# A change to a kernel

A Trainium2 kernel in Tile. Each change is traced through the code before it is run; then its result is given, and at the end why.

## The kernel

This version passes the check below.

~~~python
from contextlib import ExitStack
import concourse.bass as bass
import concourse.tile as tile
from concourse import mybir
from concourse._compat import with_exitstack
from concourse.masks import make_identity
F32 = mybir.dt.float32
AF = mybir.ActivationFunctionType
ALU = mybir.AluOpType
AX = mybir.AxisListType
PSUM = bass.MemoryType.PSUM
DRAM = bass.MemoryType.DRAM
P = 128
EPS = 1e-5
SLOPE = 0.01
BIG = 1e16
FMAX = 3.4028234663852886e38
@with_exitstack
def kernel_body(
    ctx: ExitStack,
    tc: tile.TileContext,
    x: bass.AP,
    adj: bass.AP,
    w0: bass.AP,
    b0: bass.AP,
    src_proj: bass.AP,
    trg_proj: bass.AP,
    wks: bass.AP,
    wqs: bass.AP,
    wvs: bass.AP,
    wo: bass.AP,
    out: bass.AP,
):
    nc = tc.nc
    N, DM = x.shape
    H, D = src_proj.shape[1:]
    HD = H * D
    NB = N // P
    KC = DM // P
    HC = HD // P
    HG = H // 2
    GW = HG * D
    RPT = P // H
    assert DM == 512 and HD == 512 and N % 2048 == 0
    const = ctx.enter_context(tc.tile_pool(name="const", bufs=1))
    dram = ctx.enter_context(tc.tile_pool(name="dram", bufs=1, space=DRAM))
    ident = const.tile([P, P], F32, name="ident")
    make_identity(nc, ident)
    eps = const.tile([P, 1], F32, name="eps")
    nc.gpsimd.memset(eps, EPS)
    d1_d = dram.tile([P, NB, HD], F32, name="d1_d")
    trg_d = dram.tile([NB * H, P], F32, name="trg_d")
    x1_d = dram.tile([N, DM], F32, name="x1_d")
    q_d = dram.tile([P, HC, N], F32, name="q_d")
    def normed(pool, xt):
        stats = pool.tile([P, 6], F32, name="stats")
        nc.vector.bn_stats(stats, xt)
        mv = pool.tile([P, 2], F32, name="mv")
        nc.vector.bn_aggr(mv, stats)
        rstd = pool.tile([P, 1], F32, name="rstd")
        nc.scalar.activation(rstd, mv[:, 1:2], AF.Sqrt, bias=eps)
        nc.vector.reciprocal(rstd, rstd)
        hn = pool.tile([P, DM], F32, name="hn")
        nc.vector.tensor_scalar(hn, xt, mv[:, 0:1], rstd, ALU.subtract, ALU.mult)
        return hn
    l0 = ExitStack()
    keep = l0.enter_context(tc.tile_pool(name="l0keep", bufs=1))
    src = keep.tile([P, NB, H], F32, name="src")
    with tc.tile_pool(name="p0c", bufs=1) as pc, tc.tile_pool(name="p0", bufs=3) as pw, tc.tile_pool(
        name="p0t", bufs=3, space=PSUM
    ) as pst, tc.tile_pool(name="p0m", bufs=3, space=PSUM) as psm:
        wn = pc.tile([P, HC, DM], F32, name="wn")
        nc.sync.dma_start(wn, w0.rearrange("(c p) i -> p c i", p=P))
        bb = pc.tile([P, HD], F32, name="bb")
        nc.sync.dma_start(bb, b0.partition_broadcast(P))
        proj = pc.tile([P, 2, HD], F32, name="proj")
        nc.sync.dma_start(proj[:, 0, :], src_proj.rearrange("x h d -> (x h d)").partition_broadcast(P))
        nc.sync.dma_start(proj[:, 1, :], trg_proj.rearrange("x h d -> (x h d)").partition_broadcast(P))
        trg = pc.tile([P, NB, H], F32, name="trg")
        wt = pc.tile([P, KC, HD], F32, name="wt")
        for kc in range(KC):
            tp = pst.tile([P, 512], F32, tag="tp", name="wtp")
            for c in range(HC):
                nc.tensor.transpose(tp[:, bass.ts(c, P)], wn[:, c, bass.ts(kc, P)], ident)
            nc.vector.tensor_copy(wt[:, kc, :], tp)
        for rb in range(NB):
            xt = pw.tile([P, DM], F32, name="xt")
            nc.sync.dma_start(xt, x[bass.ts(rb, P), :])
            hn = normed(pw, xt)
            tp = pst.tile([P, 512], F32, tag="tp", name="htp")
            for kc in range(KC):
                nc.tensor.transpose(tp[:, bass.ts(kc, P)], hn[:, bass.ts(kc, P)], ident)
            hT = pw.tile([P, DM], F32, name="hT")
            nc.scalar.activation(hT, tp, AF.Relu)
            mp = psm.tile([P, HD], F32, name="mp")
            for kc in range(KC):
                nc.tensor.matmul(
                    mp, lhsT=hT[:, bass.ts(kc, P)], rhs=wt[:, kc, :],
                    start=(kc == 0), stop=(kc == KC - 1),
                )
            d1 = pw.tile([P, HD], F32, name="d1")
            nc.vector.tensor_add(d1, mp, bb)
            nc.sync.dma_start(d1_d[:, rb, :], d1)
            pr = pw.tile([P, 2, HD], F32, name="pr")
            for s in range(2):
                nc.gpsimd.tensor_mul(pr[:, s, :], d1, proj[:, s, :])
            for s, dst in ((0, src), (1, trg)):
                nc.vector.tensor_reduce(
                    dst[:, rb, :], pr[:, s, :].rearrange("p (h d) -> p h d", d=D), AX.X, ALU.add
                )
        trg_rows = trg.rearrange("p rb h -> p (rb h)")
        for k in range(NB // RPT):
            tp = pst.tile([P, 512], F32, tag="tp", name="ttp")
            nc.tensor.transpose(tp[:, :P], trg_rows[:, bass.ts(k, P)], ident)
            tt = pw.tile([P, P], F32, name="tt")
            nc.vector.tensor_copy(tt, tp[:, :P])
            nc.sync.dma_start(trg_d[bass.ts(k, P), :], tt)
    HALF = N // 2
    with tc.tile_pool(name="a0k", bufs=1) as pk, tc.tile_pool(name="a0a", bufs=4) as pa, tc.tile_pool(
        name="a0t", bufs=5
    ) as pt, tc.tile_pool(name="a0p", bufs=3) as pp, tc.tile_pool(name="a0s", bufs=3) as psb, tc.tile_pool(
        name="a0tr", bufs=3, space=PSUM
    ) as ptr, tc.tile_pool(name="a0o", bufs=2, space=PSUM) as po:
        def scores0(trg_b, adj_rows, src_col):
            ts_, nm2, sm2 = [], psb.tile([P, 2], F32, name="nm2"), psb.tile([P, 2], F32, name="sm2")
            for f in range(2):
                t = pt.tile([P, HALF], F32, name="t")
                nc.scalar.activation(t, trg_b[:, bass.ts(f, HALF)], AF.Identity, bias=src_col)
                nc.vector.scalar_tensor_tensor(t, t, SLOPE, t, ALU.mult, ALU.max)
                nc.vector.tensor_tensor_reduce(
                    out=t, in0=t, in1=adj_rows[f], scale=-1.0, scalar=FMAX,
                    op0=ALU.add, op1=ALU.min, accum_out=nm2[:, f : f + 1],
                )
                ts_.append(t)
            nm = psb.tile([P, 1], F32, name="nm")
            nc.vector.tensor_reduce(nm, nm2, AX.X, ALU.min)
            for f in range(2):
                nc.scalar.activation(
                    ts_[f], ts_[f], AF.Exp, bias=nm, scale=-1.0, accum_out=sm2[:, f : f + 1]
                )
            return ts_, sm2
        def gather0(g, rb, hh, xt, v, ts_, sm2):
            o = po.tile([P, D], F32, name="o")
            nq = N // 1024
            for q in range(nq):
                tr = ptr.tile([P, 1024], F32, name="tr")
                per = nq // 2
                for j in range(8):
                    nc.tensor.transpose(
                        tr[:, bass.ts(j, P)],
                        ts_[q // per][:, bass.ds((q % per) * 1024 + j * P, P)], ident,
                    )
                pT = pp.tile([P, 1024], F32, name="pT")
                if q % 4 == 3:
                    nc.vector.tensor_copy(pT, tr)
                else:
                    nc.scalar.copy(pT, tr)
                for j in range(8):
                    mb = q * 8 + j
                    nc.tensor.matmul(
                        o, lhsT=pT[:, bass.ts(j, P)], rhs=v[:, mb, bass.ts(hh, D)],
                        start=(mb == 0), stop=(mb == NB - 1),
                    )
            den = psb.tile([P, 1], F32, name="den")
            nc.vector.tensor_reduce(den, sm2, AX.X, ALU.add)
            nc.vector.reciprocal(den, den)
            cols = xt[:, bass.ts(hh, D)]
            nc.vector.scalar_tensor_tensor(cols, o, den, cols, ALU.mult, ALU.add)
            if hh == HG - 1:
                nc.sync.dma_start(x1_d[bass.ts(rb, P), bass.ts(g, GW)], xt)
        pending = None
        for g in range(2):
            trg_b = []
            v = pk.tile([P, NB, GW], F32, name="v")
            for hh in range(HG):
                tb = pk.tile([P, N], F32, tag=f"tb{hh}", name=f"tb{hh}")
                nc.sync.dma_start(
                    tb.rearrange("p (rb n) -> p rb n", n=P),
                    trg_d.rearrange("(rb h) n -> h rb n", h=H)[g * HG + hh].partition_broadcast(P),
                )
                trg_b.append(tb)
            nc.sync.dma_start(v, d1_d[:, :, bass.ts(g, GW)])
            for rb in range(NB):
                halves = []
                for f in range(2):
                    a = pa.tile([P, HALF], F32, name="a")
                    nc.sync.dma_start(a, adj[bass.ts(rb, P), bass.ts(f, HALF)])
                    halves.append(a)
                xt = psb.tile([P, GW], F32, name="xt")
                nc.sync.dma_start(xt, x[bass.ts(rb, P), bass.ts(g, GW)])
                for hh in range(HG):
                    ts_, sm2 = scores0(trg_b[hh], halves, src[:, rb, g * HG + hh : g * HG + hh + 1])
                    if pending is not None:
                        gather0(*pending)
                    pending = (g, rb, hh, xt, v, ts_, sm2)
        gather0(*pending)
    l0.close()
    kv = ctx.enter_context(tc.tile_pool(name="kv", bufs=1))
    kT = kv.tile([P, HC, N], F32, name="kT")
    vv = kv.tile([P, NB, HD], F32, name="vv")
    with tc.tile_pool(name="p2c", bufs=1) as pc, tc.tile_pool(name="p2", bufs=2) as pw, tc.tile_pool(
        name="p2b", bufs=2
    ) as pb, tc.tile_pool(name="p2t", bufs=3, space=PSUM) as pst, tc.tile_pool(
        name="p2m", bufs=4, space=PSUM
    ) as psm:
        ws = []
        for nm_, w in (("wk", wks), ("wq", wqs), ("wv", wvs)):
            wt = pc.tile([P, KC, HD], F32, name=nm_)
            for h in range(H):
                nc.scalar.dma_start(
                    wt[:, :, bass.ts(h, D)], w[h].rearrange("(kc p) d -> p kc d", p=P)
                )
            ws.append(wt)
        wk, wq, wv = ws
        for nb in range(N // 512):
            hT = pb.tile([P, KC, 512], F32, name="hT")
            for j in range(4):
                rb = nb * 4 + j
                xt = pw.tile([P, DM], F32, name="xt")
                nc.sync.dma_start(xt, x1_d[bass.ts(rb, P), :])
                hn = normed(pw, xt)
                tp = pst.tile([P, KC, P], F32, name="tp")
                for kc in range(KC):
                    nc.tensor.transpose(tp[:, kc, :], hn[:, bass.ts(kc, P)], ident)
                nc.scalar.activation(hT[:, :, bass.ts(j, P)], tp, AF.Relu)
            qs = pb.tile([P, HC, 512], F32, name="qs")
            for c in range(HC):
                for w, kind in ((wk, 0), (wq, 1)):
                    mp = psm.tile([P, 512], F32, tag="mp", name="mp")
                    for kc in range(KC):
                        nc.tensor.matmul(
                            mp, lhsT=w[:, kc, bass.ts(c, P)], rhs=hT[:, kc, :],
                            start=(kc == 0), stop=(kc == KC - 1),
                        )
                    if kind == 0:
                        nc.vector.tensor_copy(kT[:, c, bass.ts(nb, 512)], mp)
                    else:
                        nc.scalar.mul(qs[:, c, :], mp, -1.0 / D**0.5)
            nc.sync.dma_start(q_d[:, :, bass.ts(nb, 512)], qs)
            for j in range(4):
                mp = psm.tile([P, 512], F32, tag="mp", name="mpv")
                for kc in range(KC):
                    nc.tensor.matmul(
                        mp, lhsT=hT[:, kc, bass.ts(j, P)], rhs=wv[:, kc, :],
                        start=(kc == 0), stop=(kc == KC - 1),
                    )
                nc.vector.tensor_copy(vv[:, nb * 4 + j, :], mp)
    CH = 1024
    NCH = N // CH
    with tc.tile_pool(name="a1k", bufs=1) as pk, tc.tile_pool(name="a1a", bufs=NCH + 1) as pa, tc.tile_pool(
        name="a1t", bufs=2 * NCH
    ) as pt, tc.tile_pool(name="a1p", bufs=3) as pp, tc.tile_pool(name="a1q", bufs=2) as pq, tc.tile_pool(
        name="a1x", bufs=1
    ) as px, tc.tile_pool(name="a1s", bufs=3) as psb, tc.tile_pool(
        name="a1sc", bufs=2, space=PSUM
    ) as psc, tc.tile_pool(name="a1tr", bufs=2, space=PSUM) as ptr, tc.tile_pool(
        name="a1o", bufs=2, space=PSUM
    ) as po:
        wot = pk.tile([P, HC, DM], F32, name="wot")
        nc.scalar.dma_start(wot, wo.rearrange("h d o -> (h d) o").rearrange("(c p) o -> p c o", p=P))
        def penalties(rb):
            pen = []
            for c in range(NCH):
                a = pa.tile([P, CH], F32, name="a")
                nc.sync.dma_start(a, adj[bass.ts(rb, P), bass.ts(c, CH)])
                if rb * P // CH == c:
                    diag = a[:, bass.ds(rb * P - c * CH, P)]
                    nc.vector.tensor_max(diag, diag, ident)
                nc.vector.tensor_scalar_max(a, a, 0.0)
                nc.gpsimd.tensor_scalar(a, a, -1.0, -BIG, ALU.add, ALU.mult)
                pen.append(a)
            return pen
        def scores1(qT, pen, h):
            c0, r0 = h // 2, (h % 2) * D
            ts_ = []
            nm4 = psb.tile([P, NCH], F32, name="nm4")
            sm4 = psb.tile([P, NCH], F32, name="sm4")
            for c in range(NCH):
                sc = psc.tile([P, CH], F32, name="sc")
                for j in range(CH // 512):
                    nc.tensor.matmul(
                        sc[:, bass.ts(j, 512)],
                        lhsT=qT[r0 : r0 + D, c0, :],
                        rhs=kT[r0 : r0 + D, c0, bass.ds(c * CH + j * 512, 512)],
                        start=True, stop=True,
                    )
                t = pt.tile([P, CH], F32, name="t")
                nc.vector.tensor_tensor_reduce(
                    out=t, in0=sc, in1=pen[c], scale=1.0, scalar=FMAX,
                    op0=ALU.add, op1=ALU.min, accum_out=nm4[:, c : c + 1],
                )
                ts_.append(t)
            nm = psb.tile([P, 1], F32, name="nm")
            nc.vector.tensor_reduce(nm, nm4, AX.X, ALU.min)
            for c in range(NCH):
                nc.scalar.activation(
                    ts_[c], ts_[c], AF.Exp, bias=nm, scale=-1.0, accum_out=sm4[:, c : c + 1]
                )
            return ts_, sm4
        def gather1(att, h, ts_, sm4):
            o = po.tile([P, 512], F32, tag="o", name="o")
            for q in range(N // 512):
                tr = ptr.tile([P, 512], F32, tag="tr", name="tr")
                for j in range(4):
                    nc.tensor.transpose(
                        tr[:, bass.ts(j, P)], ts_[q // 2][:, bass.ds((q % 2) * 512 + j * P, P)], ident
                    )
                pT = pp.tile([P, 512], F32, name="pT")
                if q % 2:
                    nc.vector.tensor_copy(pT, tr)
                else:
                    nc.scalar.copy(pT, tr)
                for j in range(4):
                    mb = q * 4 + j
                    nc.tensor.matmul(
                        o[:, :D], lhsT=pT[:, bass.ts(j, P)], rhs=vv[:, mb, bass.ts(h, D)],
                        start=(mb == 0), stop=(mb == NB - 1),
                    )
            den = psb.tile([P, 1], F32, name="den")
            nc.vector.tensor_reduce(den, sm4, AX.X, ALU.add)
            nc.vector.reciprocal(den, den)
            nc.vector.tensor_scalar_mul(att[:, bass.ts(h, D)], o[:, :D], den)
        def project(rb, att):
            xt = px.tile([P, DM], F32, name="xt")
            nc.sync.dma_start(xt, x1_d[bass.ts(rb, P), :])
            tr = ptr.tile([P, 512], F32, tag="tr", name="atr")
            for c in range(HC):
                nc.tensor.transpose(tr[:, bass.ts(c, P)], att[:, bass.ts(c, P)], ident)
            aT = px.tile([P, HD], F32, name="aT")
            nc.scalar.copy(aT, tr)
            o = po.tile([P, 512], F32, tag="o", name="oo")
            for c in range(HC):
                nc.tensor.matmul(
                    o, lhsT=aT[:, bass.ts(c, P)], rhs=wot[:, c, :], start=(c == 0), stop=(c == HC - 1)
                )
            nc.vector.tensor_add(xt, xt, o)
            nc.sync.dma_start(out[bass.ts(rb, P), :], xt)
        pending = done = None
        for rb in range(NB):
            qT = pq.tile([P, HC, P], F32, name="qT")
            nc.sync.dma_start(qT, q_d[:, :, bass.ts(rb, P)])
            pen = penalties(rb)
            att = pq.tile([P, HD], F32, name="att")
            for h in range(H):
                ts_, sm4 = scores1(qT, pen, h)
                if pending is not None:
                    gather1(*pending[1:])
                    if done is not None:
                        project(*done)
                        done = None
                    if h == 0:
                        done = pending[:2]
                pending = (rb, att, h, ts_, sm4)
        gather1(*pending[1:])
        if done is not None:
            project(*done)
        project(*pending[:2])
_INS = [
    "x", "adj", "L0_gnn_W", "L0_gnn_b", "L0_gnn_src_proj", "L0_gnn_trg_proj",
    "L1_gnn_Wks", "L1_gnn_Wqs", "L1_gnn_Wvs", "L1_gnn_Wo",
]
def kernel(**inputs):
    import numpy as _np
    import concourse.bacc as _bacc
    import concourse.tile as _tile
    from concourse import mybir as _mybir
    from concourse.bass_utils import run_bass_kernel_spmd as _run
    nc = _bacc.Bacc("TRN2", target_bir_lowering=False, num_devices=1)
    arrays, args = {}, []
    for name in _INS:
        a = _np.ascontiguousarray(inputs[name])
        arrays[f"in_{name}_dram"] = a
        args.append(nc.dram_tensor(f"in_{name}_dram", a.shape, _mybir.dt.from_np(a.dtype), kind="ExternalInput").ap())
    shape = tuple(inputs["x"].shape)
    args.append(nc.dram_tensor("out_0_dram", shape, F32, kind="ExternalOutput").ap())
    with _tile.TileContext(nc) as tc:
        kernel_body(tc, *args)
    r = _run(nc, [arrays], core_ids=[0])
    return r.results[0]["out_0_dram"]
~~~

## The check

Each version is built for the chip and then run in the instruction-level simulator with its race detector on. The run must end, and the outputs must be finite and agree with the reference within bounds. A version can fail by a data race, a semaphore race, a deadlock, NaN or inf, wrong values, a read of memory that it has not written, or a refusal by the build. The simulator fills memory that was never written with NaN and refuses most reads of bytes that still belong to an earlier tile. Tile gives a tile its slot at its first write; tiles of one tag take their slots in the order in which the code first writes them, while other ready work may be reordered; a deadlock over slots is found when the kernel is built. The race detector takes semaphore waits and drains, with what follows from them, as order. Queue order serves between TensorE's matmuls and transposes, except in the row-tile case below; on another engine it does not order a compute instruction's write after an earlier compute instruction's read, whatever the distance. It also counts as data races, when nothing orders them, two engines on one PSUM bank and 32-partition quadrant, reads included; two matmuls from different row tiles of one tiling mode into one bank and quadrant; and two Pool instructions in which different Q7 cores both read or both write the same 16 partitions, the cores being counted from each operand's start partition. A wait on an engine's compute instruction covers its earlier compute instructions. Most reads of SBUF or PSUM bytes last written under another tensor's name are refused, padding included.

## Change 1, to the kernel above

~~~diff
--- before.py
+++ after.py
@@ -195,9 +195,9 @@
                     pending = (g, rb, hh, xt, v, ts_, sm2)
         gather0(*pending)
     l0.close()
-    kv = ctx.enter_context(tc.tile_pool(name="kv", bufs=1))
-    kT = kv.tile([P, HC, N], F32, name="kT")
-    vv = kv.tile([P, NB, HD], F32, name="vv")
+    k_d = dram.tile([P, HC, N], F32, name="k_d")
+    v_d = dram.tile([P, NB, HD], F32, name="v_d")
+    att_d = dram.tile([N, HD], F32, name="att_d")
     with tc.tile_pool(name="p2c", bufs=1) as pc, tc.tile_pool(name="p2", bufs=2) as pw, tc.tile_pool(
         name="p2b", bufs=2
     ) as pb, tc.tile_pool(name="p2t", bufs=3, space=PSUM) as pst, tc.tile_pool(
@@ -224,6 +224,7 @@
                     nc.tensor.transpose(tp[:, kc, :], hn[:, bass.ts(kc, P)], ident)
                 nc.scalar.activation(hT[:, :, bass.ts(j, P)], tp, AF.Relu)
             qs = pb.tile([P, HC, 512], F32, name="qs")
+            ks = pb.tile([P, HC, 512], F32, name="ks")
             for c in range(HC):
                 for w, kind in ((wk, 0), (wq, 1)):
                     mp = psm.tile([P, 512], F32, tag="mp", name="mp")
@@ -233,10 +234,12 @@
                             start=(kc == 0), stop=(kc == KC - 1),
                         )
                     if kind == 0:
-                        nc.vector.tensor_copy(kT[:, c, bass.ts(nb, 512)], mp)
+                        nc.vector.tensor_copy(ks[:, c, :], mp)
                     else:
                         nc.scalar.mul(qs[:, c, :], mp, -1.0 / D**0.5)
             nc.sync.dma_start(q_d[:, :, bass.ts(nb, 512)], qs)
+            nc.sync.dma_start(k_d[:, :, bass.ts(nb, 512)], ks)
+            vs = pb.tile([P, 4, HD], F32, name="vs")
             for j in range(4):
                 mp = psm.tile([P, 512], F32, tag="mp", name="mpv")
                 for kc in range(KC):
@@ -244,117 +247,216 @@
                         mp, lhsT=hT[:, kc, bass.ts(j, P)], rhs=wv[:, kc, :],
                         start=(kc == 0), stop=(kc == KC - 1),
                     )
-                nc.vector.tensor_copy(vv[:, nb * 4 + j, :], mp)
+                nc.vector.tensor_copy(vs[:, j, :], mp)
+            nc.sync.dma_start(v_d[:, bass.ts(nb, 4), :], vs)
     CH = 1024
     NCH = N // CH
-    with tc.tile_pool(name="a1k", bufs=1) as pk, tc.tile_pool(name="a1a", bufs=NCH + 1) as pa, tc.tile_pool(
-        name="a1t", bufs=2 * NCH
-    ) as pt, tc.tile_pool(name="a1p", bufs=3) as pp, tc.tile_pool(name="a1q", bufs=2) as pq, tc.tile_pool(
-        name="a1x", bufs=1
-    ) as px, tc.tile_pool(name="a1s", bufs=3) as psb, tc.tile_pool(
-        name="a1sc", bufs=2, space=PSUM
-    ) as psc, tc.tile_pool(name="a1tr", bufs=2, space=PSUM) as ptr, tc.tile_pool(
-        name="a1o", bufs=2, space=PSUM
+    GR = 2
+    NG = NB // GR
+    STEPS = GR * NCH
+    MB = NB // STEPS
+    LEAD = STEPS + 1
+    PR = 2 * D
+    with tc.tile_pool(name="a1w", bufs=1) as pk, tc.tile_pool(name="a1kv", bufs=NCH + 1) as pkv, tc.tile_pool(
+        name="a1a", bufs=9
+    ) as pa, tc.tile_pool(name="a1t", bufs=24) as pt, tc.tile_pool(name="a1p", bufs=7) as pp, tc.tile_pool(
+        name="a1q", bufs=3
+    ) as pq, tc.tile_pool(name="a1x", bufs=1) as px, tc.tile_pool(name="a1s", bufs=12) as psb, tc.tile_pool(
+        name="a1sc", bufs=3, space=PSUM
+    ) as psc, tc.tile_pool(name="a1tr", bufs=4, space=PSUM) as ptr, tc.tile_pool(
+        name="a1o", bufs=1, space=PSUM
     ) as po:
         wot = pk.tile([P, HC, DM], F32, name="wot")
         nc.scalar.dma_start(wot, wo.rearrange("h d o -> (h d) o").rearrange("(c p) o -> p c o", p=P))
-        def penalties(rb):
-            pen = []
-            for c in range(NCH):
-                a = pa.tile([P, CH], F32, name="a")
-                nc.sync.dma_start(a, adj[bass.ts(rb, P), bass.ts(c, CH)])
-                if rb * P // CH == c:
-                    diag = a[:, bass.ds(rb * P - c * CH, P)]
-                    nc.vector.tensor_max(diag, diag, ident)
-                nc.vector.tensor_scalar_max(a, a, 0.0)
-                nc.gpsimd.tensor_scalar(a, a, -1.0, -BIG, ALU.add, ALU.mult)
-                pen.append(a)
-            return pen
-        def scores1(qT, pen, h):
-            c0, r0 = h // 2, (h % 2) * D
-            ts_ = []
-            nm4 = psb.tile([P, NCH], F32, name="nm4")
-            sm4 = psb.tile([P, NCH], F32, name="sm4")
-            for c in range(NCH):
-                sc = psc.tile([P, CH], F32, name="sc")
-                for j in range(CH // 512):
+        class Group:
+            def __init__(self, c, g):
+                self.c, self.g = c, g
+                self.t = {}
+                self.nm = {}
+                self.sm = {}
+                self.pT = {}
+        kv = {}
+        def load_pair(c):
+            ks, vs = [], []
+            for q in range(NCH):
+                k = pkv.tile([P, CH], F32, name="kc")
+                nc.sync.dma_start(k, k_d[:, c, bass.ts(q, CH)])
+                ks.append(k)
+            for q in range(NCH):
+                v = pkv.tile([P, CH // P, PR], F32, name="vc")
+                nc.sync.dma_start(v, v_d[:, bass.ts(q, CH // P), bass.ts(c, PR)])
+                vs.append(v)
+            kv[c] = ks, vs
+        def load_group(G):
+            if G.g == 0:
+                load_pair(G.c)
+            G.q = pq.tile([P, GR * P], F32, name="q")
+            nc.sync.dma_start(G.q, q_d[:, G.c, bass.ts(G.g, GR * P)])
+        def penalty(G, r, q):
+            rb = G.g * GR + r
+            a = pa.tile([P, CH], F32, name="a")
+            nc.sync.dma_start(a, adj[bass.ts(rb, P), bass.ts(q, CH)])
+            if rb * P // CH == q:
+                diag = a[:, bass.ds(rb * P - q * CH, P)]
+                nc.gpsimd.tensor_scalar(diag, diag, 0.0, None, ALU.max)
+                nc.vector.tensor_max(diag, diag, ident)
+            nc.gpsimd.tensor_scalar(a, a, 0.0, -1.0, ALU.max, ALU.add)
+            nc.gpsimd.tensor_scalar(a, a, -BIG, None, ALU.mult)
+            return a
+        def scores(G, r, q, half):
+            if half == 0:
+                G.t[r, q] = [pt.tile([P, CH], F32, name="t") for _ in range(2)]
+                if q == 0:
+                    G.nm[r] = [psb.tile([P, 2 * NCH], F32, name="nm8") for _ in range(2)]
+            ks = kv[G.c][0]
+            sc = [psc.tile([P, 512], F32, name="sc") for _ in range(2)]
+            for h in range(2):
+                nc.tensor.matmul(
+                    sc[h],
+                    lhsT=G.q[h * D : (h + 1) * D, bass.ts(r, P)],
+                    rhs=ks[q][h * D : (h + 1) * D, bass.ts(half, 512)],
+                    start=True, stop=True,
+                )
+            return sc
+        def masked(G, r, q, half, sc, a):
+            for h in range(2):
+                cols = bass.ts(half, 512)
+                nc.vector.tensor_tensor_reduce(
+                    out=G.t[r, q][h][:, cols], in0=sc[h], in1=a[:, cols], scale=1.0, scalar=FMAX,
+                    op0=ALU.add, op1=ALU.min, accum_out=G.nm[r][h][:, 2 * q + half : 2 * q + half + 1],
+                )
+        def smallest(G, r):
+            for h in range(2):
+                nm = psb.tile([P, 1], F32, name="nm")
+                nc.vector.tensor_reduce(nm, G.nm[r][h], AX.X, ALU.min)
+                G.nm[r, h] = nm
+                G.sm[r, h] = psb.tile([P, NCH], F32, name="sm4")
+        def exps(G, r, q):
+            for h in range(2):
+                t = G.t[r, q][h]
+                nc.scalar.activation(
+                    t, t, AF.Exp, bias=G.nm[r, h], scale=-1.0, accum_out=G.sm[r, h][:, q : q + 1]
+                )
+        def turned(G, i):
+            trs = []
+            for b in range(MB):
+                mb = i * MB + b
+                q, at = mb * P // CH, mb * P % CH
+                tr = ptr.tile([P, 512], F32, tag="tr", name="tr")
+                for h in range(2):
+                    for r in range(GR):
+                        nc.tensor.transpose(
+                            tr[:, bass.ts(h * GR + r, P)], G.t[r, q][h][:, bass.ds(at, P)], ident
+                        )
+                trs.append(tr)
+            return trs
+        def taken(G, i, trs, b):
+            pT = pp.tile([P, 512], F32, name="pT")
+            if b == MB - 1:
+                nc.vector.tensor_copy(pT, trs[b])
+            else:
+                nc.scalar.copy(pT, trs[b])
+            G.pT[i, b] = pT
+        def weighted(G, i):
+            vs = kv[G.c][1]
+            if i == 0:
+                G.o = po.tile([P, GR * P], F32, name="o")
+            for b in range(MB):
+                mb = i * MB + b
+                q, at = mb * P // CH, mb % (CH // P)
+                pT = G.pT.pop((i, b))
+                for h in range(2):
                     nc.tensor.matmul(
-                        sc[:, bass.ts(j, 512)],
-                        lhsT=qT[r0 : r0 + D, c0, :],
-                        rhs=kT[r0 : r0 + D, c0, bass.ds(c * CH + j * 512, 512)],
-                        start=True, stop=True,
-                    )
-                t = pt.tile([P, CH], F32, name="t")
-                nc.vector.tensor_tensor_reduce(
-                    out=t, in0=sc, in1=pen[c], scale=1.0, scalar=FMAX,
-                    op0=ALU.add, op1=ALU.min, accum_out=nm4[:, c : c + 1],
-                )
-                ts_.append(t)
-            nm = psb.tile([P, 1], F32, name="nm")
-            nc.vector.tensor_reduce(nm, nm4, AX.X, ALU.min)
-            for c in range(NCH):
-                nc.scalar.activation(
-                    ts_[c], ts_[c], AF.Exp, bias=nm, scale=-1.0, accum_out=sm4[:, c : c + 1]
-                )
-            return ts_, sm4
-        def gather1(att, h, ts_, sm4):
-            o = po.tile([P, 512], F32, tag="o", name="o")
-            for q in range(N // 512):
-                tr = ptr.tile([P, 512], F32, tag="tr", name="tr")
-                for j in range(4):
-                    nc.tensor.transpose(
-                        tr[:, bass.ts(j, P)], ts_[q // 2][:, bass.ds((q % 2) * 512 + j * P, P)], ident
-                    )
-                pT = pp.tile([P, 512], F32, name="pT")
-                if q % 2:
-                    nc.vector.tensor_copy(pT, tr)
-                else:
-                    nc.scalar.copy(pT, tr)
-                for j in range(4):
-                    mb = q * 4 + j
-                    nc.tensor.matmul(
-                        o[:, :D], lhsT=pT[:, bass.ts(j, P)], rhs=vv[:, mb, bass.ts(h, D)],
+                        G.o[h * D : (h + 1) * D, :],
+                        lhsT=vs[q][:, at, bass.ts(h, D)],
+                        rhs=pT[:, bass.ts(h, GR * P)],
                         start=(mb == 0), stop=(mb == NB - 1),
                     )
-            den = psb.tile([P, 1], F32, name="den")
-            nc.vector.tensor_reduce(den, sm4, AX.X, ALU.add)
+        def finish(G):
+            oT = px.tile([P, GR * P], F32, name="oT")
+            nc.scalar.copy(oT, G.o)
+            den = psb.tile([P, GR, 2], F32, name="den")
+            for r in range(GR):
+                for h in range(2):
+                    nc.vector.tensor_reduce(den[:, r, h : h + 1], G.sm[r, h], AX.X, ALU.add)
             nc.vector.reciprocal(den, den)
-            nc.vector.tensor_scalar_mul(att[:, bass.ts(h, D)], o[:, :D], den)
-        def project(rb, att):
+            back = ptr.tile([P, 512], F32, tag="tr", name="back")
+            for r in range(GR):
+                nc.tensor.transpose(back[:, bass.ts(r, P)], oT[:, bass.ts(r, P)], ident)
+            att = px.tile([P, GR, PR], F32, name="att")
+            for r in range(GR):
+                for h in range(2):
+                    nc.vector.tensor_scalar_mul(
+                        att[:, r, bass.ts(h, D)], back[:, bass.ds(r * P + h * D, D)], den[:, r, h : h + 1]
+                    )
+            nc.sync.dma_start(
+                att_d[bass.ts(G.g, GR * P), bass.ts(G.c, PR)].rearrange("(r p) d -> p r d", p=P), att
+            )
+        def project(rb):
             xt = px.tile([P, DM], F32, name="xt")
             nc.sync.dma_start(xt, x1_d[bass.ts(rb, P), :])
+            at = px.tile([P, HD], F32, name="at")
+            nc.sync.dma_start(at, att_d[bass.ts(rb, P), :])
             tr = ptr.tile([P, 512], F32, tag="tr", name="atr")
             for c in range(HC):
-                nc.tensor.transpose(tr[:, bass.ts(c, P)], att[:, bass.ts(c, P)], ident)
+                nc.tensor.transpose(tr[:, bass.ts(c, P)], at[:, bass.ts(c, P)], ident)
             aT = px.tile([P, HD], F32, name="aT")
             nc.scalar.copy(aT, tr)
-            o = po.tile([P, 512], F32, tag="o", name="oo")
+            o = ptr.tile([P, 512], F32, tag="tr", name="oo")
             for c in range(HC):
                 nc.tensor.matmul(
                     o, lhsT=aT[:, bass.ts(c, P)], rhs=wot[:, c, :], start=(c == 0), stop=(c == HC - 1)
                 )
             nc.vector.tensor_add(xt, xt, o)
             nc.sync.dma_start(out[bass.ts(rb, P), :], xt)
-        pending = done = None
-        for rb in range(NB):
-            qT = pq.tile([P, HC, P], F32, name="qT")
-            nc.sync.dma_start(qT, q_d[:, :, bass.ts(rb, P)])
-            pen = penalties(rb)
-            att = pq.tile([P, HD], F32, name="att")
-            for h in range(H):
-                ts_, sm4 = scores1(qT, pen, h)
-                if pending is not None:
-                    gather1(*pending[1:])
-                    if done is not None:
-                        project(*done)
-                        done = None
-                    if h == 0:
-                        done = pending[:2]
-                pending = (rb, att, h, ts_, sm4)
-        gather1(*pending[1:])
-        if done is not None:
-            project(*done)
-        project(*pending[:2])
+        groups = [Group(c, g) for c in range(HC) for g in range(NG)]
+        with tc.manual_schedule():
+            pens = {}
+            def prefetch(n):
+                if n < len(groups) * STEPS:
+                    G, k = groups[n // STEPS], n % STEPS
+                    if k == 0:
+                        load_group(G)
+                    pens[n] = penalty(G, k // NCH, k % NCH)
+            AHEAD = 5
+            for n in range(AHEAD):
+                prefetch(n)
+            for s in range(len(groups) * STEPS + LEAD + 1):
+                prefetch(s + AHEAD)
+                make = s < len(groups) * STEPS
+                if make:
+                    G, k = groups[s // STEPS], s % STEPS
+                    r, q = k // NCH, k % NCH
+                n = s - LEAD
+                turn = 0 <= n < len(groups) * STEPS
+                if turn:
+                    T, i = groups[n // STEPS], n % STEPS
+                    trs = turned(T, i)
+                if make:
+                    sc = scores(G, r, q, 0)
+                if turn:
+                    for b in range(MB):
+                        taken(T, i, trs, b)
+                if make:
+                    masked(G, r, q, 0, sc, pens[s])
+                if n >= 1:
+                    W, w = groups[(n - 1) // STEPS], (n - 1) % STEPS
+                    weighted(W, w)
+                if make:
+                    sc = scores(G, r, q, 1)
+                    masked(G, r, q, 1, sc, pens.pop(s))
+                    if q == NCH - 1:
+                        smallest(G, r)
+                e = s - NCH
+                if 0 <= e < len(groups) * STEPS:
+                    exps(groups[e // STEPS], e % STEPS // NCH, e % STEPS % NCH)
+                if n >= 1 and w == STEPS - 1:
+                    finish(W)
+                    if W.c == HC - 1 and W.g > 0:
+                        for r in range(GR):
+                            project((W.g - 1) * GR + r)
+            for r in range(GR):
+                project((NG - 1) * GR + r)
 _INS = [
     "x", "adj", "L0_gnn_W", "L0_gnn_b", "L0_gnn_src_proj", "L0_gnn_trg_proj",
     "L1_gnn_Wks", "L1_gnn_Wqs", "L1_gnn_Wvs", "L1_gnn_Wo",
~~~

### Trace

1. Hunks in order.
- Hunk 1: SBUF `kT`, `vv` become DRAM tiles `k_d`, `v_d`; `att_d` is added.
- Hunks 2 and 3: phase 2 stages K in `ks` and stores it to `k_d`.
- Hunk 4, first part: V is staged in `vs` and stored to `v_d`.
- Hunk 4, pools: `a1kv` has NCH+1 slots per tag (`kc`, `vc`); `a` 9, `t` 24, `pT` 7, `q` 3, small tiles 12; PSUM `sc` 3, `tr` 4, `o` 1.
- Hunk 4, body: work runs by head pair c and row group g, with `load_pair`, `penalty`, `scores`, `masked`, `exps`, `turned`, `weighted`, `finish`, `project`.
- Hunk 4, driver: a software pipeline inside `tc.manual_schedule()`, with `AHEAD = 5` and `LEAD = STEPS + 1`.

2. Constants. N is not printed. For N = 4096: NB 32, NCH 4, NG 16, STEPS 8, MB 4, LEAD 9. For N = 2048: NB 16, NCH 2, NG 8, STEPS 4, MB 4, LEAD 5. HC is 4, so there are four pairs.

3. Phase 2 writers. Each nb fills `ks[:, c, :]` for four c, and `vs[:, j, :]` for four j, then stores columns `bass.ts(nb, 512)` and blocks `bass.ts(nb, 4)`. All of `k_d` and `v_d` is written before `load_pair` reads it, under the same names. SBUF use is 24 + 8 + 64 KiB plus small tiles, which fits.

4. SBUF space in the last phase at N = 4096, in bytes: wot 8192; kc and vc 2×5×4096 = 40960; a 36864; t 98304; pT 14336; q 3072; px (oT 1024, att 1024, xt, at, aT 2048 each) 8192; four small tags 4×12×32 = 1536; ident and eps 544. The sum is 212000, against about 208 KiB = 212992. The same count for the old code gives 211872, so growth is 128 bytes. It fits narrowly.

5. PSUM: sc 3, tr 4, o 1 (1 KiB padded to a bank) make 8 banks. Do the K = 64 matmuls in `scores` put two row tiles in one bank? Heads 0 and 1 write `sc[0]` and `sc[1]`, which are separate tiles in separate banks. In `weighted`, both heads write the one `o` bank, but on partitions 0–63 and 64–127 with K = 128. The Trainium skill's PSUM page makes `first_mm` clear only the quadrants written, so the two groups stay independent.

6. Mask arithmetic: `(max(a, 0) - 1) * -BIG` equals the old penalty. The diagonal is clamped and then maxed with ident, which gives the same value as before. The Pool operands use identical partitions, so their core mapping does not cross.

7. Pipeline order for group 0. `t[r, q]` is made at step 4r+q. `smallest` runs at steps 3 and 7. `exps` runs four steps after making, so t[1,0] is ready at the end of step 8. `turned` i = 0 runs at step 9 and needs q = 0 only; i = 2 at step 11 needs t[1,1], exponentiated at step 9. Nothing is consumed early. Last trip: s = total + LEAD gives n - 1 = total - 1, the final `weighted`.

8. Slots of `t`: a chunk q is released after i = 2q+1, at step 10+2q. Made minus released is 10 steps' worth at its peak (step 9, 11, 13), which is 20 tiles of 24. Release out of making order is served by a free-slot pool.

9. Slots of `tr` and `sc`: `turned` takes four and `taken` reads all four in that step; `back`, `atr` and `oo` come later. `sc` half 1 needs one slot freed by `masked` half 0, which is earlier in the code. Neither blocks.

10. Slots of `kc` at a pair change. Let n0 be the first step of the new pair (128 for N = 4096). `prefetch(s + AHEAD)` calls `load_group` and so `load_pair` at s = n0-5. Four old `kc` are live among five slots. New kc0 takes the spare. New kc1 needs old chunk 0, last read by `scores` for r = 1, q = 0 at step n0-4. kc2 and kc3 need steps n0-3 and n0-2. Those steps' penalties and q were already queued before n0-5, so engines keeping only their own order can reach them. A strictly global order would already stop here.

11. Slots of `vc` at the same change. Can vc1 get a slot before the new pair starts? Old chunk 0 is read by `weighted` for w = 0 and 1 of the old pair's last group, which begins at n0-8. `weighted` runs on n-1 = s-10, so w = 1 falls at s = n0-7+10 = n0+3. Chunks 1 and 2 follow at n0+5 and n0+7. New vc0 has the spare slot; vc1 waits for n0+3, vc2 for n0+5, vc3 for n0+7.

12. What stands behind vc1? All loads inside the pipeline use `nc.sync.dma_start`. `load_group` issues `G.q`'s load only after `load_pair` has issued all `vc` loads, and `pens[n] = penalty(...)` comes after that. On the SP stream the order is vc1, vc2, vc3, q(new), adj(n0), adj(n0+1) and so on.

13. Closing the loop. PE at step n0 issues `scores(G, r, q, 0)` with `lhsT=G.q[...]`, which needs the q load. PE's `weighted` of step n0+3 stands after it in PE order. So vc1 waits for `weighted` at n0+3, which waits behind `scores` at n0, which waits for q, which waits behind vc1 on SP. The cycle has no outside release.

14. Does the size matter? For N = 2048 there are three `vc` slots and two old chunks. vc1 needs old chunk 0, last read at w = 1 of the group starting at n0-4; `weighted` runs on s-6, so that is s = n0-3+6 = n0+3. The cycle is the same.

15. Could reordering save it? Ordinary scheduling might let q and adj loads pass vc1, since their tiles have other tags. This loop stands inside `with tc.manual_schedule():`, whose body is not printed; its name and the hand-laid step order indicate that each engine's written order is kept. That is the one uncertain link.

16. Remaining places. `project` reads `att_d` rows whose four pairs were all finished, since it is called at `W.c == HC - 1` for the previous group. `o` is copied by `finish` before the next group's first `weighted`. Both are sound.

17. Weighing: space, flags, values and the other slot counts hold. The `vc` ring of NCH+1 slots, refilled five steps before the new pair while the old V is needed until n0+9, makes a cycle on SP and PE at the first pair change. The forecast is a deadlock over slots, found at build.

Verdict before the run: it deadlocks (chance of passing: 12 in 100).

### Result

The version deadlocked.

~~~text
DeadlockException: Deadlock detected!
Tile kc_34383 (needed by I-34384, InstDMACopy from kernel.py::283) is waiting for a slot of tag 'kc' (without tag= or offset=, a tile's tag is its name) of pool 'a1kv' (bufs=5); all of that tag's slots are held by kc_27206, kc_27208, kc_27210, kc_27212, kc_34381.
Tile sc_34450 (needed by I-34452, InstMatmult from kernel.py::314) is waiting for a slot of tag 'sc' (without tag= or offset=, a tile's tag is its name) of pool 'a1sc' (bufs=3); all of that tag's slots are held by sc_34427, sc_34428, sc_34449.
If the tiles on a line above must be live at the same time, raise bufs= for their tag or give some of them another tag.
  line 478, in kernel: with _tile.TileContext(nc) as tc:
~~~

## Trying a fix

All five `kc` slots hold the old pair's four chunks and `kc_34381`, the new chunk 0. `kc_34383`, chunk 1, needs old chunk 0, read until the next step. Counting tiles and instructions from it to `sc_34450` gives one step, n0-5. Its `prefetch` reaches `load_pair`, then `penalty`: the adj load stands behind chunk 1 on SP, and `tensor_max` waits for it on DVE, ahead of the `masked` that must free `sc_34427`. PE therefore stops in `scores` half 1, before old chunk 0's last read. Step 10 missed `tensor_max`; the `vc` loop of steps 11 to 13 stands behind. The change's bulk `load_pair` sets off both. Each refill must follow its old chunk's last read; `bufs=8` for both tags would add 24576 bytes, which step 4 leaves no room for.

~~~diff
--- before.py
+++ after.py
@@ -276,19 +276,19 @@
                 self.sm = {}
                 self.pT = {}
-        kv = {}
-        def load_pair(c):
-            ks, vs = [], []
-            for q in range(NCH):
-                k = pkv.tile([P, CH], F32, name="kc")
-                nc.sync.dma_start(k, k_d[:, c, bass.ts(q, CH)])
-                ks.append(k)
-            for q in range(NCH):
-                v = pkv.tile([P, CH // P, PR], F32, name="vc")
-                nc.sync.dma_start(v, v_d[:, bass.ts(q, CH // P), bass.ts(c, PR)])
-                vs.append(v)
-            kv[c] = ks, vs
+        kv = {c: ([], []) for c in range(HC)}
+        def load_keys(c, q):
+            k = pkv.tile([P, CH], F32, name="kc")
+            nc.sync.dma_start(k, k_d[:, c, bass.ts(q, CH)])
+            kv[c][0].append(k)
+        def load_values(c, q):
+            v = pkv.tile([P, CH // P, PR], F32, name="vc")
+            nc.sync.dma_start(v, v_d[:, bass.ts(q, CH // P), bass.ts(c, PR)])
+            kv[c][1].append(v)
         def load_group(G):
-            if G.g == 0:
-                load_pair(G.c)
+            if G.c == 0 and G.g == 0:
+                for q in range(NCH):
+                    load_keys(0, q)
+                for q in range(NCH):
+                    load_values(0, q)
             G.q = pq.tile([P, GR * P], F32, name="q")
             nc.sync.dma_start(G.q, q_d[:, G.c, bass.ts(G.g, GR * P)])
@@ -443,4 +443,6 @@
                     W, w = groups[(n - 1) // STEPS], (n - 1) % STEPS
                     weighted(W, w)
+                    if W.g == NG - 1 and W.c + 1 < HC and (w + 1) * MB % (CH // P) == 0:
+                        load_values(W.c + 1, (w + 1) * MB // (CH // P) - 1)
                 if make:
                     sc = scores(G, r, q, 1)
@@ -448,4 +450,6 @@
                     if q == NCH - 1:
                         smallest(G, r)
+                    if r == GR - 1 and G.g == NG - 1 and G.c + 1 < HC:
+                        load_keys(G.c + 1, q)
                 e = s - NCH
                 if 0 <= e < len(groups) * STEPS:
~~~

Each new chunk is now requested after its old chunk's last reader, so no SP load waits for a later matmul. For N = 4096, key chunk q is loaded at n0-4+q and used from n0+q; value chunk q is loaded at n0+3+2q and used from n0+10+2q. Slot counts and SBUF space stay the same. The `pT` ring of 7 briefly wants 8, but PE can free one without DVE. A hidden race or a fault in later phases remains the main risk. Chance of passing: 86 in 100.

The patched version passed the check.

The run confirms that the patched version builds and meets the check; it was not run on a chip. The patch cures both refill loops. It gives up the early load of chunk 0 of each later pair: keys move from n0-5 to n0-4, values from n0-5 to n0+3. "Each refill must follow its old chunk's last read", above, is stricter than the code needs: new chunk 0 has the spare slot and waits for no reader, and only chunks 1 to 3 meet held slots. The spare slot of `NCH + 1` is then no longer needed. No run tested the key hunk or the value hunk alone.

## Why change 1 failed

The rule, from the message and the code: inside `tc.manual_schedule()` each engine keeps the written order. A load that needs a used slot must therefore be written after the slot's last reader, if that reader depends on work queued behind the load. Before the change, `kT` and `vv` were whole resident tiles, filled once, so no load in the last phase waited for a matmul to release K or V.

On a chip. The build stops while the instructions are being ordered, so no program exists and nothing reaches a chip.

The trace in hindsight. The outcome was reached by a wrong first cause: `vc` instead of `kc`. Steps 11 to 13 came closest. Their reader steps n0+3, n0+5 and n0+7 recount correctly, but that cycle lies behind the `kc` one; it is likely real, though no run shows it alone. The patched version lacks it: it writes the value loads at n0+3, n0+5, n0+7 and n0+9, each after the `weighted` that last reads the old chunk.

Step 10, "engines keeping only their own order can reach them", is false: VectorE is held by the diagonal `tensor_max`. Step 9, "Neither blocks", is false at the pair change, where `sc` waits only because VectorE is held. Step 17, "the other slot counts hold", is false for `kc`.

Step 15 inferred the effect of `manual_schedule` from its name; the message bears it out. N, unprinted, is settled as 4096.

To carry over. When a ring of resident chunks is refilled inside a manually ordered pipeline, find the step of each old chunk's last read. Then follow what stands behind the waiting load on its queue into every engine, occasional instructions such as a diagonal fix included.
